# A change to a kernel

A Trainium2 kernel in raw Bass. Each change is traced through the code before it is run; then its result is given, and at the end why.

## The inputs

From the reference program:

~~~python
kernel_name = 'mk_adj_resnorm_d2_adj_r2_100cc3'
~~~

The reference program's inputs, by name, type and shape:

~~~text
x: float32 [8, 1024, 64]
adj: float32 [1024, 1024]
L0_gnn_weight: float32 [320, 64]
L0_gnn_bias: float32 [64]
L1_gnn_Wh: float32 [8, 64, 128]
L1_gnn_bh: float32 [8, 128]
L1_gnn_W_out: float32 [1024, 64]
L1_gnn_b_out: float32 [64]
~~~

## The kernel

This version passes the check below. Parts that the changes do not touch are left out, as marked.

~~~python
from contextlib import ExitStack
import concourse.bass as bass
from concourse import mybir
P = 128
ALU = mybir.AluOpType
ACT = mybir.ActivationFunctionType
F32 = mybir.dt.float32
F32R = mybir.dt.float32r
BF16 = mybir.dt.bfloat16
F8 = mybir.dt.float8e4
I32 = mybir.dt.int32
AX_X = mybir.AxisListType.X
NEG_INF = -1e16
LOWEST = -3e38
FAR = -(2.0 ** 100)
SLOPE = 0.01
# ... lines 17 to 26 stand in the diff
class Memory:
    def __init__(self, nc):
        self.nc = nc
        self.base = (nc.sbuf_base + 63) // 64 * 64
        self.top = self.base
    def here(self, name, shape, dt=F32, size=4):
# ... lines 33 to 35 left out
        at, self.top = self.top, self.top + (n + 31) // 32 * 32
        return self.nc.alloc_sbuf_tensor_at(name, shape, dt, offset=at), at
    def new(self, name, shape, dt=F32, size=4):
        return self.here(name, shape, dt, size)[0]
    def at(self, offset, name, shape, dt=F32):
        return self.nc.alloc_sbuf_tensor_at(name, shape, dt, offset=offset)
def program(nc, x, adj, w0, b0, wh, bh, wout, bout, out):
    B, N, C = x.shape
    H, _, D = wh.shape
    NT = N // P
    assert 2 * C == P and D == P and N == 2 * BANK and B == 8 and H == 8 and NT == 8
    with ExitStack() as ctx:
        def sem(name):
            return ctx.enter_context(nc.semaphore(name))
        x1_dram = nc.dram_tensor("x1_scratch", [B, P, NT * C], F32, kind="Internal").ap()
        mem = Memory(nc)
        graph = mem.new("graph", [P, NT, N])
# ... lines 53 to 61 stand in the diff
        out_bias = mem.new("out_bias", [P, C])
        general = mem.new("general", [P, 1], I32)
        work = mem.top
        prologue(nc, sem, mem, locals())
        mem.top = work
        attention(nc, sem, mem, locals())
# ... lines 68 to 75 stand in the diff
    with ExitStack() as tmp:
        bank = tmp.enter_context(nc.psum_tensor("pro_psum", [P, 8, BANK], F32))
        adj_hi = mem.new("adj_hi", [P, NT, N], F32R)
        adj_lo = mem.new("adj_lo", [P, NT, N], F32R)
        v_hi, v_hi_at = mem.here("v_hi", [P, NT, BC], F32R)
        v_lo, v_lo_at = mem.here("v_lo", [P, NT, BC], F32R)
        x0 = mem.new("x0", [P, NT, BC])
        rows, rows_at = mem.here("rows", [P, 2, B, C])
        sq = mem.new("sq", [P, 2, B, C])
        junk = mem.new("pro_junk", [P, N], BF16, 2)
        bias0 = mem.new("bias0", [P, C])
        stat = mem.new("stat", [P, 2, 4, B])
        half = mem.new("half", [P, B])
        lows = mem.new("lows", [P, NT])
        diag = mem.new("diag", [P, NT])
        lone = mem.new("lone", [P, NT])
        still = mem.new("still", [P, NT])
        bad = mem.new("bad", [P, 8])
        flags = mem.new("flags", [P, 4 * H])
        seen, least, found = (flags[:, k:k + n] for k, n in ((0, H + 2), (H + 2, H + 1), (2 * H + 3, H + 4)))
        u_hi = mem.at(env["turned_at"], "u_hi", [P, NT, BC], F32R)
        u_lo = mem.at(env["turned_at"] + 16 * KB, "u_lo", [P, NT, BC], F32R)
        xt_parts = [mem.at(env["mask_at"], "xt_first", [P, 2, N]), mem.at(rows_at, "xt_last", [P, 2, N])]
        wk = mem.at(env["w_last_at"], "wk", [P, 5, C])
        wbd = mem.at(env["w_last_at"] + 5 * C * 4, "wbd", [P, 3, 2, C])
# ... lines 101 to 115 left out
        s_xtr = sem("p_x_turned")
        s_xtc = sem("p_x_turned_copied")
        s_wbd = sem("p_w_combined")
        s_wtr = sem("p_w_turned")
# ... lines 120 to 126 stand in the diff
        s_u = sem("p_u")
        s_uc = sem("p_u_high")
        s_ud = sem("p_u_low_and_own_part")
# ... lines 130 to 155 left out
        m_banks = bank[:, 6:8, :].rearrange("p a (h k c) -> p (a h) k c", k=2, c=C)
        @block.sync
        def _(sp):
            for t in range(NT):
                sp.dma_start(graph[:, t, :], adj[t * P:(t + 1) * P, :]).then_inc(s_adj[t], 16)
            sp.wait_ge(s_wc, 1)
            for k in range(2):
                sp.dma_start(w_head[k * C:k * C + 1], bh.rearrange("(a h) d -> a h d", a=1)).then_inc(s_wbh, 16)
            sp.wait_ge(s_av, NT)
            sp.dma_start(w_last[:], wout.rearrange("(h d) c -> d h c", d=D)).then_inc(s_wl, 16)
            for t in range(NT):
                sp.wait_ge(s_x1, t + 1)
                sp.dma_start(x1_dram.rearrange("b p (t c) -> p t b c", c=C)[:, t], rows[:, t % 2]
                             ).then_inc(s_st[t % 2], 16)
            for k in range(2):
                sp.wait_ge(s_st[k], 16 * (NT // 2))
            sp.wait_ge(s_wbh, 32)
            sp.wait_ge(s_wl, 16)
        @block.scalar
        def _(act):
            for k in range(2):
                act.dma_start(wk[k * C:(k + 1) * C], w0.rearrange("(k c) o -> c k o", c=C)).then_inc(s_wk, 16)
            for k in range(2):
                act.dma_start(w_head[k * C:(k + 1) * C], wh.rearrange("h c d -> c h d")).then_inc(s_wh, 16)
            for b in range(B):
# ... lines 181 to 185 left out
            act.dma_start(out_bias[:], bout.rearrange("(a c) -> a c", a=1).broadcast_to([P, C])).then_inc(s_b, 16)
            for b in range(NP):
                for t in range(2 * b, 2 * b + 2):
                    act.wait_ge(s_tr, t + 1)
                    nc.scalar.activation(adj_hi[:, :, t * P:(t + 1) * P], adj_banks(t), ACT.Copy).then_inc(s_ahi, 1)
                if b == 0:
                    act.wait_ge(s_wtr, 1)
                    for k in range(2):
                        nc.scalar.activation(w_t[:, :, k, :], bank[:, 4, :].rearrange("p (h c) -> p h c", h=H),
                                             ACT.Copy).then_inc(s_wtc, 1)
                    act.wait_ge(s_m, 1)
                    nc.scalar.activation(m_table[:], m_banks, ACT.Copy).then_inc(s_mhi, 1)
                act.wait_ge(s_xtr, b + 1)
                nc.scalar.activation(xt(b), x_banks(b).rearrange("p t n -> p (t n)"), ACT.Copy).then_inc(s_xtc, 1)
            for t in range(NT):
                act.wait_ge(s_u, t + 1)
                nc.scalar.activation(u_hi[:, t].rearrange("p (b n) -> p b n", b=NP), u_banks(t)[:, :, 1],
                                     ACT.Copy).then_inc(s_uc, 1)
# ... lines 204 to 210 stand in the diff
                wait(act, s_ssq, t - 1)
                nc.scalar.activation(sq[:, t % 2], rows[:, t % 2], ACT.Square).then_inc(s_sq, 1)
        @block.gpsimd
        def _(pool):
            nc.gpsimd.memset(ident[:], 0.0)
            nc.gpsimd.memset(wbd[:], 0.0)
            nc.gpsimd.memset(ones[:], 1.0)
            nc.gpsimd.memset(half[:], -0.5).then_inc(s_blank, 1)
            pool.wait_ge(s_blank, 1)
            nc.gpsimd.affine_select(out=ident[:], in_=ident[:], compare_op=ALU.not_equal, fill=1.0, base=0,
# ... lines 221 to 225 left out
            nc.gpsimd.tensor_tensor(w_head[:], w_head[:], w_first[:], ALU.subtract).then_inc(s_wc, 1)
            pool.wait_ge(s_b, 32)
            for t in range(NT):
                pool.wait_ge(s_ud, t + 1)
                nc.gpsimd.tensor_tensor(x0[:, t].rearrange("p (b c) -> p b c", b=B),
                                        x0[:, t].rearrange("p (b c) -> p b c", b=B),
                                        bias0[:].rearrange("p (a c) -> p a c", a=1).broadcast_to([P, B, C]),
                                        ALU.add).then_inc(s_own, 1)
            for t in range(NT):
                pool.wait_ge(s_sum, t + 1)
                nc.gpsimd.tensor_scalar(stat[:, t % 2, 1], stat[:, t % 2, 0], -1.0 / C, 0.0,
                                        ALU.mult, ALU.add).then_inc(s_lp, 1)
                pool.wait_ge(s_ssq, t + 1)
                nc.gpsimd.tensor_scalar(stat[:, t % 2, 3], stat[:, t % 2, 2], 1.0 / C, EPS,
                                        ALU.mult, ALU.add).then_inc(s_lp, 1)
                pool.wait_ge(s_lp, 3 * t + 2)
                nc.gpsimd.tensor_tensor(stat[:, t % 2, 3], stat[:, t % 2, 3], half[:], ALU.pow).then_inc(s_lp, 1)
                pool.wait_ge(s_gt, t + 1)
                cols = slice(t * P, (t + 1) * P)
                nc.gpsimd.tensor_tensor(turned[:, :, cols], turned[:, :, cols], adj_hi[:, :, cols].bitcast(F32),
                                        ALU.add).then_inc(s_gth, 1)
        @block.vector
        def _(dve):
            dve.wait_ge(s_id, 1)
            nc.vector.tensor_scalar(far[:], ident[:], FAR, None, ALU.mult)
# ... lines 251 to 253 left out
            for k, part in enumerate(diagonal):
                nc.vector.tensor_tensor(wbd[part, 2, k, :], wk[part, 1, :], wk[part, 3, :], ALU.add).then_inc(s_wbd, 1)
                nc.vector.tensor_tensor(wbd[part, 1, k, :], wk[part, 2, :], wk[part, 4, :], ALU.add).then_inc(s_wbd, 1)
            dve.wait_ge(s_wbd, 4)
            for k, part in enumerate(diagonal):
                nc.vector.tensor_tensor(wbd[part, 0, k, :], wk[part, 0, :], wbd[part, 1, k, :],
                                        ALU.subtract).then_inc(s_wbd, 1)
            dve.wait_ge(s_wbd, 6)
            for k, part in enumerate(diagonal):
                nc.vector.tensor_tensor(wbd[part, 1, k, :], wbd[part, 1, k, :], wbd[part, 1, k, :],
                                        ALU.add).then_inc(s_wbd, 1)
            dve.wait_ge(s_wh, 32)
            nc.vector.tensor_reduce(seen[:, 0:H], w_head[:], AX_X, ALU.max).then_inc(s_wabs, 1)
            nc.vector.tensor_reduce(least[:, 0:H], w_head[:], AX_X, ALU.min).then_inc(s_wabs, 1)
            for t in range(NT):
# ... lines 269 to 278 stand in the diff
                nc.vector.tensor_tensor(dst, u_banks(t)[:, :, 0], dst, ALU.add)
                nc.vector.tensor_tensor(u_lo[:, t].rearrange("p (b n) -> p b n", b=NP), u_banks(t)[:, :, 1],
                                        u_hi[:, t].bitcast(F32).rearrange("p (b n) -> p b n", b=NP),
                                        ALU.subtract).then_inc(s_ud, 1)
            for t in range(NT):
                nc.vector.tensor_reduce(lows[:, t:t + 1], graph[:, t, :], AX_X, ALU.min).then_inc(s_bad, 1)
                wait(dve, s_bad, 3 * t)
                nc.vector.scalar_tensor_tensor(out=junk[:], in0=adj_hi[:, t].bitcast(F32), scalar=0.0, in1=graph[:, t],
# ... lines 287 to 289 left out
                nc.vector.scalar_tensor_tensor(out=junk[:, 0:P], in0=graph[:, t, t * P:(t + 1) * P], scalar=1.0,
                                               in1=ident[:], op0=ALU.mult, op1=ALU.mult,
# ... lines 292 to 295 left out
                nc.vector.tensor_tensor(v_lo[:, t], bank[:, t % 2, :], v_hi[:, t].bitcast(F32),
                                        ALU.subtract).then_inc(s_vlo, 1)
            dve.wait_ge(s_wl, 16)
            nc.vector.tensor_reduce(seen[:, H:H + 1], w_last[:].rearrange("p h c -> p (h c)"), AX_X,
                                    ALU.max).then_inc(s_wabs, 1)
            nc.vector.tensor_reduce(least[:, H:H + 1], w_last[:].rearrange("p h c -> p (h c)"), AX_X,
                                    ALU.min).then_inc(s_wabs, 1)
            dve.wait_ge(s_wabs, 4)
            nc.vector.tensor_tensor(seen[:, 0:H + 1], seen[:, 0:H + 1], least, ALU.subtract).then_inc(s_wabs, 1)
            def residual(t):
# ... lines 306 to 310 left out
                nc.vector.tensor_tensor(rows[:, t % 2].rearrange("p b c -> p (b c)"), bank[:, t % 2, :], x0[:, t],
                                        ALU.add).then_inc(s_r, 1)
                dve.wait_ge(s_r, t + 1)
                nc.vector.reduce_sum(stat[:, t % 2, 0], rows[:, t % 2], AX_X).then_inc(s_sum, 1)
            def turn_graph(t):
                cols = slice(t * P, (t + 1) * P)
                nc.vector.scalar_tensor_tensor(out=turned[:, :, cols], in0=adj_hi[:, :, cols].bitcast(F32), scalar=0.0,
                                               in1=adj_lo[:, :, cols].bitcast(F32), op0=ALU.is_equal,
                                               op1=ALU.add).then_inc(s_gt, 1)
                nc.vector.tensor_scalar(mask[:, :, cols], adj_hi[:, :, cols].bitcast(F32), 0.0, None, ALU.is_equal,
                                        saturate=False).then_inc(s_mask, 1)
            def spread(row):
                return row.rearrange("p (b c) -> p b c", c=1).broadcast_to([P, B, C])
            for t in range(NT):
# ... lines 325 to 328 left out
                nc.vector.tensor_tensor(rows[:, k], rows[:, k], spread(stat[:, k, 1]), ALU.add).then_inc(s_cen, 1)
# ... lines 330 to 355 left out
            nc.vector.tensor_copy(general[:], found[:, H + 2:H + 3])
        @block.tensor
        def _(pe):
            pe.wait_ge(s_id, 1)
            for b in range(NP):
                for t in range(2 * b, 2 * b + 2):
# ... lines 362 to 364 left out
                    for j in range(NT):
                        last = nc.tensor.transpose(adj_banks(t)[:, j, :], graph[:, t, j * P:(j + 1) * P], ident[:])
                    last.then_inc(s_tr, 1)
                if b == 0:
                    pe.wait_ge(s_wh, 32)
                    for h in range(H):
                        last = nc.tensor.transpose(bank[:, 4, h * C:(h + 1) * C], w_head[0:C, h, :], ident[0:C, 0:C])
                    last.then_inc(s_wtr, 1)
                    pe.wait_ge(s_wtc, 2)
                    for h in range(H):
                        wt = w_t[:, h].rearrange("p k c -> p (k c)")
                        last = nc.tensor.matmul(m_banks[:, h].rearrange("p k c -> p (k c)"), wt, wt,
                                                start=True, stop=True)
# ... lines 378 to 384 stand in the diff
                    last = nc.tensor.transpose(x_banks(b)[:, t, :], x0[:, t, b * P:(b + 1) * P], ident[:])
                last.then_inc(s_xtr, 1)
            pe.wait_ge(s_wbd, 8)
            pe.wait_ge(s_xtc, NP)
            pe.wait_ge(s_alo, NT)
            for t in range(NT):
                if t >= 2:
                    pe.wait_ge(s_ud, t - 1)
                for b in range(NP):
                    last = nc.tensor.matmul(bank[:, 4 * (t % 2) + b, 0:4 * C], xt(b)[:, t * P:(t + 1) * P],
                                            wbd[:, 0:2].rearrange("p k b c -> p (k b c)"), start=True, stop=True)
                last.then_inc(s_u, 1)
            pe.wait_ge(s_ud, NT)
            def adj_product(t, hi, lo, fresh):
                cols = slice(t * P, (t + 1) * P)
                for j in range(NT):
# ... lines 401 to 410 left out
                    last = nc.tensor.matmul(bank[:, t % 2, :], adj_lo[:, j, cols], hi[:, j, :], start=False,
                                            stop=(j == NT - 1))
                last.then_inc(s_av, 1)
# ... lines 414 to 421 left out
            pe.wait_ge(s_seen, 1)
            pe.wait_ge(s_wabs, 5)
            nc.tensor.matmul(bank[:, 2, 0:H + 2], ones[:], seen, start=True, stop=True).then_inc(s_found, 1)
# ... lines 425 to 432 stand in the diff
    TILES = JOBS * NT
    END = (JOBS + 5) * NT
    max_dram = nc.dram_tensor("max_scratch", [2, N], F32, kind="Internal").ap()
    sum_dram = nc.dram_tensor("sum_scratch", [2, 2, BANK], F32, kind="Internal").ap()
    h_dram = nc.dram_tensor("h_scratch", [B, P, BANK], F32, kind="Internal").ap()
    with ExitStack() as ctx:
        def ps(name, shape):
            return ctx.enter_context(nc.psum_tensor(name, shape, F32))
        scores = ps("scores", [P, 2, N])
        mixed = ps("mixed", [P, BANK])
# ... lines 443 to 461 stand in the diff
        fin = mem.at(acted_at, "fin", [P, NT, C])
# ... lines 463 to 479 stand in the diff
        s_mst = sem("max_stored")
        s_mxb = [sem(f"max_spread{k}") for k in range(2)]
        s_sub = sem("shifted")
# ... lines 483 to 486 left out
        s_sb = sem("sum_spread")
        s_rc = sem("recip_ready")
        s_norm = sem("mixed_normalised")
# ... lines 490 to 504 stand in the diff
        s_x1 = sem("x1_b_loaded")
        s_fd = sem("fin_steps_dve")
        s_fq = sem("fin_squares")
# ... lines 508 to 512 left out
        def group(j):
            return j // H if j < HEADS else B + j - HEADS
        def job_after(n):
            return (n + 1) * H if n < B else HEADS + n - B + 1
        def half(a):
            return slice(a * BANK, (a + 1) * BANK)
        def part(a):
            return slice(a * C, (a + 1) * C)
        def place(g):
            return ring[:, g % RING]
        def spread(row):
            return row.rearrange("p (t c) -> p t c", c=1).broadcast_to([P, NT, C])
        def is_head(q):
            return 0 <= q < HEADS
        def is_out(q):
            return HEADS <= q < JOBS
        block = ctx.enter_context(nc.Block())
        @block.sync
        def _(sp):
# ... lines 532 to 538 stand in the diff
                    sp.dma_start(max_dram[j % 2].rearrange("(t p) -> p t", p=P), row_max[:, j % 2]).then_inc(s_mst, 16)
                sp.wait_ge(s_mst, 16 * (j + 1))
                wait(sp, s_sub, NT * (j - 1))
                sp.dma_start(max_b[:, j % 2], max_dram[j % 2].rearrange("(k n) -> k n", k=1).broadcast_to([P, N])
                             ).then_inc(s_mxb[j % 2], 16)
            def spread_sum(q):
                sp.wait_ge(s_mev, q + 1)
                wait(sp, s_norm, q)
                wait(sp, s_sb, 32 * (q - 1))
                for a in range(2):
                    sp.dma_start(sum_dram[q % 2, a:a + 1], mixed_s[a * C:a * C + 1, q % 2]).then_inc(s_sst, 16)
                sp.wait_ge(s_sst, 32 * (q + 1))
# ... lines 551 to 556 stand in the diff
                if t == 0 and j < HEADS - H and j % H == 5:
# ... lines 558 to 576 stand in the diff
                if t == 7 and is_out(j - 4):
                    i = j - 4 - HEADS
                    sp.wait_ge(s_fz, i + 1)
                    sp.dma_start(out[i].rearrange("(t p) c -> p t c", p=P), y_out).then_inc(s_store, 16)
# ... lines 581 to 615 stand in the diff
                last.then_inc(s_sc, 1)
            def mix_tile(g):
                j, t = g // NT, g % NT
                n = group(j)
                if t == 0:
                    if is_head(j - 1):
                        pe.wait_ge(s_mev, j)
                    if is_out(j - 1):
                        pe.wait_ge(s_on, j - HEADS)
                    if j < HEADS:
                        pe.wait_ge(s_one, n + 1)
                    else:
# ... lines 628 to 634 stand in the diff
                        last = nc.tensor.matmul(extra[part(a), :], ones[:, 0:C], place(g)[:, half(a)],
                                                start=(t == 0), stop=(t == NT - 1))
                last.then_inc(s_mix, 1)
# ... lines 638 to 646 stand in the diff
                last.then_inc(s_post, 1)
# ... lines 648 to 686 stand in the diff
                j, t = g // NT, g % NT
                if g < TILES:
                    scores_tile(g)
                if is_head(j - 3) and t == 5:
                    head_product(j - 3)
                if is_out(j - 3) and t == 5:
# ... lines 693 to 721 stand in the diff
            def copy_mixed(q):
                act.wait_ge(s_mix, NT * (q + 1))
                wait(act, s_norm, q - 1)
                nc.scalar.activation(mixed_s[:, q % 2], mixed[:], ACT.Copy).then_inc(s_mev, 1)
            def leaky(q):
                act.wait_ge(s_post, q + 1)
                wait(act, s_out1, q)
                both = small[:].rearrange("p a n -> p (a n)")
                nc.scalar.activation(acted[:, 0], both, ACT.Relu)
                nc.scalar.activation(acted[:, 1], both, ACT.Relu, scale=-SLOPE).then_inc(s_act, 1)
            def h_rows(i):
# ... lines 733 to 772 stand in the diff
                if is_out(j - 4) and t == 2:
                    i = j - 4 - HEADS
                    act.wait_ge(s_fd, 3 * i + 3)
                    nc.scalar.activation(fin[:], fin2[:], ACT.Square).then_inc(s_fq, 1)
        @block.gpsimd
        def _(pool):
# ... lines 779 to 786 stand in the diff
                if g % NT == 0:
                    pool.wait_ge(s_mxb[j % 2], 16 * (j // 2 + 1))
                nc.gpsimd.tensor_tensor(place(g), place(g), max_b[:, j % 2], ALU.subtract).then_inc(s_sub, 1)
            put_ones(0)
            for g in range(END):
                j, t = g // NT, g % NT
                if 0 <= g - LAG_SUB < TILES:
                    shift_tile(g - LAG_SUB)
                if j % H == H - 1 and j < HEADS - H and t == 0:
                    put_ones(j // H + 1)
                if is_out(j - 4):
                    i = j - 4 - HEADS
                    if t == 0:
                        pool.wait_ge(s_fs, 2 * i + 1)
                        nc.gpsimd.tensor_scalar(stat[:, 1], stat[:, 0], -1.0 / C, 0.0, ALU.mult,
                                                ALU.add).then_inc(s_fp, 1)
                    if t == 4:
                        pool.wait_ge(s_fs, 2 * i + 2)
                        nc.gpsimd.tensor_scalar(stat[:, 3], stat[:, 2], 1.0 / C, EPS, ALU.mult,
                                                ALU.add).then_inc(s_fp, 1)
                        pool.wait_ge(s_fp, 3 * i + 2)
# ... lines 808 to 821 stand in the diff
                dve.wait_ge(s_rc, q + 1)
# ... lines 823 to 840 stand in the diff
                wait(dve, s_on, i)
                nc.vector.reciprocal(sum_b[:], extra[:]).then_inc(s_rc, 1)
                dve.wait_ge(s_rc, HEADS + i + 1)
                if i == 0:
                    dve.wait_ge(s_post, HEADS)
                wait(dve, s_row, i)
                nc.vector.tensor_tensor(mixed_n[:], mixed[:], sum_b[:], ALU.mult).then_inc(s_on, 1)
            def final_step(i, step):
                if step == 0:
                    dve.wait_ge(s_row, i + 1)
                    dve.wait_ge(s_out1, HEADS)
                    wait(dve, s_fs, 2 * i)
                    nc.vector.tensor_tensor(fin[:].rearrange("p (a k) c -> p a k c", a=2),
                                            small[:, 0].rearrange("p (k a c) -> p a k c", a=2, c=C),
                                            out_bias[:].rearrange("p (a k c) -> p a k c", a=1, k=1
                                                                  ).broadcast_to([P, 2, NT // 2, C]),
                                            ALU.add).then_inc(s_fin, 1)
                elif step == 1:
                    dve.wait_ge(s_fin, i + 1)
                    wait(dve, s_fz, i)
# ... lines 861 to 864 left out
                    nc.vector.tensor_tensor(fin2[:], fin2[:], x1_b, ALU.add).then_inc(s_fd, 1)
                    dve.wait_ge(s_fd, 3 * i + 2)
                    nc.vector.reduce_sum(stat[:, 0], fin2[:], AX_X).then_inc(s_fs, 1)
                elif step == 2:
                    dve.wait_ge(s_fp, 3 * i + 1)
                    nc.vector.tensor_tensor(fin2[:], fin2[:], spread(stat[:, 1]), ALU.add).then_inc(s_fd, 1)
# ... lines 871 to 873 left out
                else:
                    dve.wait_ge(s_fp, 3 * i + 3)
                    wait(dve, s_store, 16 * i)
                    nc.vector.tensor_tensor(y_out, fin2[:], spread(stat[:, 3]), ALU.mult).then_inc(s_fz, 1)
            def pipeline(general_graph):
                if general_graph:
                    for t in range(NT):
                        nc.vector.scalar_tensor_tensor(out=turned[:, t], in0=mask[:, t], scalar=-1.0, in1=turned[:, t],
                                                       op0=ALU.mult, op1=ALU.add).then_inc(s_gen, 1)
                    dve.wait_ge(s_gen, NT)
                    nc.vector.tensor_scalar(mask[:], mask[:], 0.0, None, ALU.mult,
# ... lines 885 to 889 left out
                def gate(g):
                    j, t = g // NT, g % NT
                    dve.wait_ge(s_sc, g + 1)
                    if t == 0:
                        wait(dve, s_mst, 16 * (j - 1))
                    if not general_graph:
                        wait(dve, s_a, g)
                        nc.vector.tensor_tensor_reduce(
                            out=junk[:], in0=scores[:, g % 2], in1=graph[:, t], scale=1.0, scalar=LOWEST,
                            op0=ALU.mult, op1=ALU.max, accum_out=row_max[:, j % 2, t:t + 1]).then_inc(s_a, 1)
                        wait(dve, s_mix, g - RING + 1)
                        nc.vector.tensor_tensor(place(g), scores[:, g % 2], turned[:, t], ALU.mult).then_inc(s_b, 1)
                        return
                    wait(dve, s_mix, g - RING + 1)
                    wait(dve, s_b, g)
                    nc.vector.tensor_tensor(place(g), scores[:, g % 2], graph[:, t], ALU.mult).then_inc(s_gen, 1)
                    dve.wait_ge(s_gen, steps(g) + 1)
                    nc.vector.tensor_scalar(junk[:], place(g), 0.0, None, ALU.is_equal).then_inc(s_gen, 1)
                    dve.wait_ge(s_gen, steps(g) + 2)
                    nc.vector.scalar_tensor_tensor(out=place(g), in0=junk[:], scalar=NEG_INF, in1=place(g),
                                                   op0=ALU.mult, op1=ALU.add).then_inc(s_gen, 1)
                    dve.wait_ge(s_gen, steps(g) + 3)
                    nc.vector.tensor_reduce(row_max[:, j % 2, t:t + 1], place(g), AX_X, ALU.max).then_inc(s_a, 1)
                    dve.wait_ge(s_a, g + 1)
                    nc.vector.tensor_tensor(place(g), scores[:, g % 2], turned[:, t], ALU.mult).then_inc(s_gen, 1)
                    dve.wait_ge(s_gen, steps(g) + 4)
                    nc.vector.tensor_scalar(junk[:], place(g), 0.0, None, ALU.is_equal).then_inc(s_gen, 1)
                    dve.wait_ge(s_gen, steps(g) + 5)
                    nc.vector.scalar_tensor_tensor(out=place(g), in0=junk[:], scalar=NEG_INF, in1=place(g),
                                                   op0=ALU.mult, op1=ALU.add).then_inc(s_b, 1)
                for g in range(END):
# ... lines 921 to 949 stand in the diff
                pipeline(False)
            with dve.Else():
                pipeline(True)
# ... lines 953 to 968 left out
~~~

## The check

Each version is built for the chip and then run in the instruction-level simulator with its race detector on. The run must end, and the outputs must be finite and agree with the reference within bounds. A version can fail by a data race, a semaphore race, a deadlock, NaN or inf, wrong values, a read of memory that it has not written, or a refusal by the build. The simulator fills memory that was never written with NaN and refuses most reads of bytes that still belong to an earlier tile.

## Change 1, to the kernel above

~~~diff
--- before.py
+++ after.py
@@ -17,10 +17,10 @@
 EPS = 1e-5
 BANK = 512
 KB = 1024
-RING = 14
-LAG_SUB = 11
-LAG_EXP = 12
-LAG_MIX = 13
+RING = 16
+LAG_SUB = 12
+LAG_EXP = 13
+LAG_MIX = 14
 def wait(eng, sem, value):
     if value > 0:
         eng.wait_ge(sem, value)
@@ -53,9 +53,9 @@
         turned, turned_at = mem.here("graph_turned", [P, NT, N])
         mask, mask_at = mem.here("mask", [P, NT, N], F8, 1)
         w_head = mem.new("w_head", [P, H, D])
-        m_table = mem.new("m_table", [P, H, 2, C], F32R)
+        m_table = mem.new("m_table", [P, H, 2, C])
         w_last, w_last_at = mem.here("w_last", [P, H, C])
-        sel = mem.new("sel", [P, 2, P])
+        mem.top = w_last_at + 4 * C * 11
         ident = mem.new("ident", [P, P])
         far = mem.new("far", [P, P], BF16, 2)
         ones = mem.new("ones", [P, P])
@@ -68,8 +68,8 @@
 def prologue(nc, sem, mem, env):
     x, adj, w0, b0, wh, bh, wout, bout = (env[k] for k in ("x", "adj", "w0", "b0", "wh", "bh", "wout", "bout"))
     B, N, C, H, D, NT = (env[k] for k in ("B", "N", "C", "H", "D", "NT"))
-    graph, turned, mask, w_head, m_table, w_last, sel, ident, far, ones, out_bias, general, x1_dram = (
-        env[k] for k in ("graph", "turned", "mask", "w_head", "m_table", "w_last", "sel", "ident", "far",
+    graph, turned, mask, w_head, m_table, w_last, ident, far, ones, out_bias, general, x1_dram = (
+        env[k] for k in ("graph", "turned", "mask", "w_head", "m_table", "w_last", "ident", "far",
                          "ones", "out_bias", "general", "x1_dram"))
     BC = B * C
     NP = B // 2
@@ -120,7 +120,6 @@
         s_wtc = sem("p_w_turned_copied")
         s_m = sem("p_m")
         s_mhi = sem("p_m_high")
-        s_mlo = sem("p_m_low")
         s_wc = sem("p_w_centred")
         s_wbh = sem("p_head_bias")
         s_wabs = sem("p_w_largest")
@@ -204,7 +203,7 @@
             for t in range(NT):
                 act.wait_ge(s_av, t + 1)
                 if t == NT - 2:
-                    act.wait_ge(s_mlo, 1)
+                    act.wait_ge(s_mhi, 1)
                 nc.scalar.activation(v_hi[:, t], bank[:, t % 2, :], ACT.Copy).then_inc(s_vhi, 1)
             for t in range(NT):
                 act.wait_ge(s_cen, t + 1)
@@ -269,10 +268,6 @@
                 dve.wait_ge(s_ahi, t + 1)
                 nc.vector.tensor_tensor(adj_lo[:, :, t * P:(t + 1) * P], adj_banks(t),
                                         adj_hi[:, :, t * P:(t + 1) * P].bitcast(F32), ALU.subtract).then_inc(s_alo, 1)
-                if t == 1:
-                    dve.wait_ge(s_mhi, 1)
-                    nc.vector.tensor_tensor(m_table[C:P], m_banks[C:P], m_table[C:P].bitcast(F32),
-                                            ALU.subtract).then_inc(s_mlo, 1)
             for t in range(NT):
                 dve.wait_ge(s_uc, t + 1)
                 dst = x0[:, t].rearrange("p (b n) -> p b n", b=NP)
@@ -378,7 +373,7 @@
                     last.then_inc(s_m, 1)
                 pe.wait_ge(s_x[b], 32)
                 if b == 1:
-                    pe.wait_ge(s_mlo, 1)
+                    pe.wait_ge(s_mhi, 1)
                 if b >= 2:
                     pe.wait_ge(s_xtc, b - 1)
                 for t in range(NT):
@@ -425,8 +420,8 @@
 def attention(nc, sem, mem, env):
     out = env["out"]
     B, N, C, H, D, NT = (env[k] for k in ("B", "N", "C", "H", "D", "NT"))
-    graph, turned, mask, w_head, m_table, w_last, sel, ident, far, ones, out_bias, general, x1_dram = (
-        env[k] for k in ("graph", "turned", "mask", "w_head", "m_table", "w_last", "sel", "ident", "far",
+    graph, turned, mask, w_head, m_table, w_last, ident, far, ones, out_bias, general, x1_dram = (
+        env[k] for k in ("graph", "turned", "mask", "w_head", "m_table", "w_last", "ident", "far",
                          "ones", "out_bias", "general", "x1_dram"))
     HEADS = B * H
     JOBS = HEADS + B
@@ -443,19 +438,17 @@
         small = ps("small", [P, 2, BANK])
         extra = ps("extra", [P, BANK])
         ring = mem.new("ring", [P, RING, N])
-        x_hi = mem.new("x_hi", [P, 2, N], F32R)
-        x_lo = mem.new("x_lo", [P, 2, N], F32R)
-        y = mem.new("y", [P, 2, N], F32R)
+        x_turned = mem.new("x_turned", [P, 2, BANK])
+        y = mem.new("y", [P, 2, N])
         max_b = mem.new("max_b", [P, 2, N])
         junk = mem.new("junk", [P, N], BF16, 2)
-        x_rows = mem.new("x_rows", [P, 4, NT, C])
+        x_rows = mem.new("x_rows", [P, 4, NT // 2, 2, C])
         mixed_s = mem.new("mixed_s", [P, 2, BANK])
         mixed_n = mem.new("mixed_n", [P, BANK])
         acted, acted_at = mem.here("acted", [P, 2, N])
         w_neg = mem.new("w_neg", [P, H, C])
         sum_b = mem.new("sum_b", [P, BANK])
-        h_acc = mem.new("h_acc", [P, 2, BANK])
-        h_in = mem.new("h_in", [P, BANK])
+        h_acc = mem.new("h_acc", [P, BANK])
         row_max = mem.new("row_max", [P, 2, NT])
         stat = mem.new("fstat", [P, 4, NT])
         consts = mem.new("consts", [P, NT])
@@ -463,17 +456,14 @@
         fin2 = mem.at(acted_at + 2 * KB, "fin2", [P, NT, C])
         x1_b, y_out = (mixed_s[:, k].rearrange("p (t c) -> p t c", c=C) for k in range(2))
         s_graph = sem("graph_parts_ready")
-        s_sel = sem("sel_ready")
         s_neg = sem("w_neg_ready")
         s_const = sem("consts_ready")
         s_xr = sem("x_rows_loaded")
         s_xt = sem("x_turned")
-        s_xh = sem("x_high")
-        s_xl = sem("x_low")
+        s_xc = sem("x_turned_copied")
         s_one = sem("x_rows_ones")
         s_yp = sem("y_product")
-        s_yh = sem("y_high")
-        s_yl = sem("y_low")
+        s_yc = sem("y_ready")
         s_sc = sem("scores_ready")
         s_a = sem("row_max_ready")
         s_b = sem("gated_ready")
@@ -490,15 +480,13 @@
         s_post = sem("head_product")
         s_act = sem("head_acted")
         s_out1 = sem("last_product")
-        s_acc = sem("h_accumulated")
+        s_acc = sem("h_last_accumulated")
+        s_hc = sem("h_copied")
         s_hst = sem("h_stored")
         s_hin = sem("h_loaded")
+        s_hy = sem("h_as_y_loaded")
         s_ht = sem("h_turned")
         s_hr = sem("h_rows_ready")
-        s_hp = sem("h_spread")
-        s_hh = sem("h_high")
-        s_hx = sem("h_low")
-        s_hy = sem("h_parts_ready")
         s_on = sem("out_normalised")
         s_row = sem("out_rows")
         s_fin = sem("fin_ready")
@@ -532,7 +520,9 @@
             def load_rows(n):
                 if n >= 4:
                     sp.wait_ge(s_mix, NT * job_after(n - 4))
-                sp.dma_start(x_rows[:, n % 4].rearrange("p t c -> p (t c)"), x1_dram[n]).then_inc(s_xr, 16)
+                for a in range(2):
+                    sp.dma_start(x_rows[:, n % 4, :, a],
+                                 x1_dram[n].rearrange("p (a k c) -> p a k c", a=2, c=C)[:, a]).then_inc(s_xr, 16)
             def spread_max(j):
                 sp.wait_ge(s_a, NT * (j + 1))
                 with nc.allow_non_contiguous_dma(reason="1024 numbers"):
@@ -551,6 +541,15 @@
                 for a in range(2):
                     sp.dma_start(sum_b[part(a)], sum_dram[q % 2, a:a + 1].broadcast_to([C, BANK])
                                  ).then_inc(s_sb, 16)
+            def load_h(i):
+                n, j = B + i, HEADS + i
+                sp.wait_ge(s_hst, 16 * (i + 1))
+                sp.wait_ge(s_sc, NT * job_after(n - 2))
+                sp.dma_start(x_turned[:, n % 2], h_dram[i]).then_inc(s_hin, 16)
+                sp.wait_ge(s_sc, NT * (j - 1))
+                for k in range(2):
+                    for a in range(2):
+                        sp.dma_start(y[part(k), j % 2, half(a)], h_dram[i, part(a)]).then_inc(s_hy, 16)
             load_rows(0)
             for g in range(END):
                 j, t = g // NT, g % NT
@@ -558,19 +557,19 @@
                     load_rows(j // H + 1)
                 if t == 1 and j >= H + 3 and (j - H - 3) % H == 0 and (j - H - 3) // H < B:
                     b = (j - H - 3) // H
-                    sp.wait_ge(s_acc, H * (b + 1))
-                    sp.dma_start(h_dram[b], h_acc[:, b % 2]).then_inc(s_hst, 16)
-                if t == 2 and 0 <= j - (HEADS - 2) < B:
-                    i = j - (HEADS - 2)
-                    sp.wait_ge(s_hst, 16 * (i + 1))
-                    wait(sp, s_hp, i)
-                    sp.dma_start(h_in[:], h_dram[i]).then_inc(s_hin, 16)
+                    if b < B - 1:
+                        sp.wait_ge(s_hc, b + 1)
+                    else:
+                        sp.wait_ge(s_acc, H)
+                    sp.dma_start(h_dram[b], h_acc[:]).then_inc(s_hst, 16)
+                if t == 0 and is_out(j + 1):
+                    load_h(j + 1 - HEADS)
                 if t == 3 and is_out(j - 3):
                     i = j - 3 - HEADS
                     sp.wait_ge(s_norm, HEADS)
                     wait(sp, s_fd, 3 * i - 1)
                     sp.dma_start(x1_b.rearrange("p t c -> p (t c)"), x1_dram[i]).then_inc(s_x1, 16)
-                if t == 5 and is_head(j - 2):
+                if t == 6 and is_head(j - 2):
                     spread_sum(j - 2)
                 if t == 7 and j < JOBS:
                     spread_max(j)
@@ -581,35 +580,34 @@
             sp.wait_ge(s_store, 16 * B)
         @block.tensor
         def _(pe):
-            def x_turn(n, a):
-                pe.wait_ge(s_xr, 16 * (n + 1))
-                wait(pe, s_xl, 2 * n + a)
-                for i in range(NT // 2):
-                    for e in range(2):
-                        last = nc.tensor.matmul(extra[part(e), i * P:(i + 1) * P], x_rows[:, n % 4, a * NT // 2 + i, :],
-                                                ident[:], start=True, stop=True)
+            def x_turn(n):
+                pe.wait_ge(s_xr, 32 * (n + 1))
+                wait(pe, s_yc, H * n - 1)
+                for k in range(NT // 2):
+                    last = nc.tensor.transpose(small[:, 1, k * P:(k + 1) * P], x_rows[:, n % 4, k].rearrange("p a c -> p (a c)"),
+                                               ident[:])
                 last.then_inc(s_xt, 1)
             def y_product(j):
-                n = group(j)
-                pe.wait_ge(s_xl, 2 * (n + 1))
-                wait(pe, s_acc, j - 4)
-                lhs = m_table[:, j % H].rearrange("p k c -> p (k c)")
+                n, q = group(j), j - 5
+                pe.wait_ge(s_xc, n + 1)
+                wait(pe, s_act, q + 1)
+                wait(pe, s_acc, q + 1 - (HEADS - H))
                 for a in range(2):
-                    nc.tensor.matmul(small[:, a], lhs, x_hi[:, n % 2, half(a)], start=True, stop=False)
-                    last = nc.tensor.matmul(small[:, a], lhs, x_lo[:, n % 2, half(a)], start=False, stop=True)
+                    last = nc.tensor.matmul(small[:, a], m_table[part(a), j % H].rearrange("p k c -> p (k c)"),
+                                            x_turned[part(a), n % 2], start=True, stop=True)
                 last.then_inc(s_yp, 1)
             def scores_tile(g):
                 j, t = g // NT, g % NT
                 n = group(j)
                 if t == 0 and j < HEADS:
-                    pe.wait_ge(s_yl, j + 1)
+                    pe.wait_ge(s_yc, j + 1)
                 if t == 0 and j >= HEADS:
-                    pe.wait_ge(s_hy, j - HEADS + 1)
+                    pe.wait_ge(s_hin, 16 * (j - HEADS + 1))
+                    pe.wait_ge(s_hy, 64 * (j - HEADS + 1))
                 wait(pe, s_b, g - 1)
-                lhs = y[:, j % 2, t * P:(t + 1) * P]
                 for a in range(2):
-                    nc.tensor.matmul(scores[:, g % 2, half(a)], lhs, x_hi[:, n % 2, half(a)], start=True, stop=False)
-                    nc.tensor.matmul(scores[:, g % 2, half(a)], lhs, x_lo[:, n % 2, half(a)], start=False, stop=False)
+                    nc.tensor.matmul(scores[:, g % 2, half(a)], y[part(a), j % 2, t * P:(t + 1) * P],
+                                     x_turned[part(a), n % 2], start=True, stop=False)
                 for a in range(2):
                     last = nc.tensor.matmul(scores[:, g % 2, half(a)], far[:], mask[:, t, half(a)],
                                             start=False, stop=True)
@@ -628,7 +626,7 @@
                         pe.wait_ge(s_hr, j - HEADS + 1)
                 pe.wait_ge(s_exp, g + 1)
                 for a in range(2):
-                    last = nc.tensor.matmul(mixed[part(a), :], x_rows[:, n % 4, t, :], place(g)[:, half(a)],
+                    last = nc.tensor.matmul(mixed[part(a), :], x_rows[:, n % 4, t % (NT // 2), t // (NT // 2)], place(g)[:, half(a)],
                                             start=(t == 0), stop=(t == NT - 1))
                 if j >= HEADS:
                     for a in range(2):
@@ -638,9 +636,10 @@
             def head_product(q):
                 pe.wait_ge(s_norm, q + 1)
                 if q + 4 < HEADS:
-                    pe.wait_ge(s_yl, q + 5)
+                    pe.wait_ge(s_yc, q + 5)
+                    pe.wait_ge(s_xc, min((q + 5) // H + 1, B))
                 else:
-                    pe.wait_ge(s_hy, q + 5 - HEADS)
+                    pe.wait_ge(s_hr, q + 5 - HEADS)
                 for a in range(2):
                     last = nc.tensor.matmul(small[:, a], w_head[part(a), q % H, :], mixed_n[part(a), :],
                                             start=True, stop=True)
@@ -648,39 +647,36 @@
             def last_product(q):
                 pe.wait_ge(s_act, q + 1)
                 pe.wait_ge(s_neg, 1)
+                b, h = q // H, q % H
+                total, first, end = small[:, 0], True, True
+                if b < B - 1:
+                    total, first, end = extra[:], h == 0, h == H - 1
+                    if first:
+                        wait(pe, s_hc, b)
                 for a in range(2):
-                    nc.tensor.matmul(small[part(a), 0, :], w_last[:, q % H, :], acted[:, 0, half(a)],
-                                     start=True, stop=False)
+                    nc.tensor.matmul(total[part(a)], w_last[:, h, :], acted[:, 0, half(a)], start=first, stop=False)
                 for a in range(2):
-                    last = nc.tensor.matmul(small[part(a), 0, :], w_neg[:, q % H, :], acted[:, 1, half(a)],
-                                            start=False, stop=True)
+                    last = nc.tensor.matmul(total[part(a)], w_neg[:, h, :], acted[:, 1, half(a)], start=False, stop=end)
                 last.then_inc(s_out1, 1)
             def h_turn(i):
                 pe.wait_ge(s_hin, 16 * (i + 1))
                 q = HEADS + i - 5
                 if is_head(q):
-                    pe.wait_ge(s_acc, q + 1)
+                    pe.wait_ge(s_acc, q + 1 - (HEADS - H))
                 else:
                     pe.wait_ge(s_fin, q - HEADS + 1)
                 for k in range(NT // 2):
-                    last = nc.tensor.transpose(small[:, 0, k * P:(k + 1) * P], h_in[:, k * P:(k + 1) * P],
-                                               ident[:])
+                    last = nc.tensor.transpose(small[:, 0, k * P:(k + 1) * P],
+                                               x_turned[:, (B + i) % 2, k * P:(k + 1) * P], ident[:])
                 last.then_inc(s_ht, 1)
-            def h_spread(i):
-                pe.wait_ge(s_hr, i + 1)
-                pe.wait_ge(s_sel, 1)
-                for a in range(2):
-                    last = nc.tensor.matmul(small[:, a], sel[:, a], h_in[:], start=True, stop=True)
-                last.then_inc(s_hp, 1)
             def out_rows(i):
                 pe.wait_ge(s_on, i + 1)
-                wait(pe, s_hy, min(i + 5, B))
+                wait(pe, s_hr, min(i + 5, B))
                 wait(pe, s_fin, i)
                 for k in range(NT // 2):
                     last = nc.tensor.transpose(small[:, 0, k * P:(k + 1) * P], mixed_n[:, k * P:(k + 1) * P], ident[:])
                 last.then_inc(s_row, 1)
-            for a in range(2):
-                x_turn(0, a)
+            x_turn(0)
             y_product(0)
             pe.wait_ge(s_graph, 1)
             for g in range(END):
@@ -693,29 +689,29 @@
                     out_rows(j - 3 - HEADS)
                 if 0 <= g - LAG_MIX < TILES:
                     mix_tile(g - LAG_MIX)
-                if j % H == H - 2 and j < HEADS - H and t in (0, 4):
-                    x_turn(j // H + 1, t // 4)
-                if is_head(j + 1):
-                    if t == 1:
-                        y_product(j + 1)
-                if is_out(j + 1):
-                    if t == 0:
-                        h_turn(j + 1 - HEADS)
-                    if t == 1:
-                        h_spread(j + 1 - HEADS)
+                if is_head(j + 1) and t == 1:
+                    y_product(j + 1)
+                if j % H == H - 2 and j < HEADS - H and t == 3:
+                    x_turn(j // H + 1)
+                if is_out(j + 1) and t == 2:
+                    h_turn(j + 1 - HEADS)
                 if is_head(j - 3) and t == 7:
                     last_product(j - 3)
         @block.scalar
         def _(act):
-            def x_high(n, a):
-                act.wait_ge(s_xt, 2 * n + a + 1)
+            def x_copy(n):
+                act.wait_ge(s_xt, n + 1)
                 if n >= 2:
                     act.wait_ge(s_sc, NT * job_after(n - 2))
-                nc.scalar.activation(x_hi[:, n % 2, half(a)], extra[:], ACT.Copy).then_inc(s_xh, 1)
-            def y_high(j):
+                nc.scalar.activation(x_turned[:, n % 2], small[:, 1], ACT.Copy).then_inc(s_xc, 1)
+            def y_copy(j):
                 act.wait_ge(s_yp, j + 1)
                 wait(act, s_sc, NT * (j - 1))
-                nc.scalar.activation(y[:, j % 2], small[:].rearrange("p a n -> p (a n)"), ACT.Copy).then_inc(s_yh, 1)
+                nc.scalar.activation(y[:, j % 2], small[:].rearrange("p a n -> p (a n)"), ACT.Copy).then_inc(s_yc, 1)
+            def h_copy(b):
+                act.wait_ge(s_out1, H * (b + 1))
+                wait(act, s_hst, 16 * b)
+                nc.scalar.activation(h_acc[:], extra[:], ACT.Copy).then_inc(s_hc, 1)
             def exp_tile(g):
                 act.wait_ge(s_sub, g + 1)
                 nc.scalar.activation(place(g), place(g), ACT.Exp).then_inc(s_exp, 1)
@@ -733,40 +729,23 @@
                 n = B + i
                 act.wait_ge(s_ht, i + 1)
                 act.wait_ge(s_mix, NT * job_after(n - 4))
-                nc.scalar.activation(x_rows[:, n % 4].rearrange("p (a k) c -> p k a c", a=2),
-                                     small[:, 0].rearrange("p (k a c) -> p k a c", a=2, c=C),
+                nc.scalar.activation(x_rows[:, n % 4].rearrange("p k a c -> p (k a c)"), small[:, 0],
                                      ACT.Copy).then_inc(s_hr, 1)
-            def h_high(i):
-                n = B + i
-                act.wait_ge(s_hp, i + 1)
-                act.wait_ge(s_sc, NT * job_after(n - 2))
-                nc.scalar.activation(x_hi[:, n % 2], small[:].rearrange("p a n -> p (a n)"), ACT.Copy).then_inc(s_hh, 1)
-            def h_parts(i):
-                j = HEADS + i
-                act.wait_ge(s_hx, i + 1)
-                act.wait_ge(s_sc, NT * (j - 1))
-                nc.scalar.activation(y[0:C, j % 2], x_hi[0:C, i % 2].bitcast(F32), ACT.Copy)
-                nc.scalar.activation(y[C:P, j % 2], x_lo[C:P, i % 2].bitcast(F32), ACT.Copy).then_inc(s_hy, 1)
-            for a in range(2):
-                x_high(0, a)
-            y_high(0)
+            x_copy(0)
+            y_copy(0)
             for g in range(END):
                 j, t = g // NT, g % NT
                 if 0 <= g - LAG_EXP < TILES:
                     exp_tile(g - LAG_EXP)
-                if j % H == H - 2 and j < HEADS - H and t in (1, 5):
-                    x_high(j // H + 1, t // 4)
-                if is_head(j + 1):
-                    if t == 2:
-                        y_high(j + 1)
-                if is_out(j + 1):
-                    if t == 0:
-                        h_rows(j + 1 - HEADS)
-                    if t == 2:
-                        h_high(j + 1 - HEADS)
-                    if t == 4:
-                        h_parts(j + 1 - HEADS)
-                if is_head(j - 2) and t == 5:
+                if is_head(j - 4) and j % H == 3 and t == 0 and j - 4 < HEADS - H:
+                    h_copy(j // H - 1)
+                if is_head(j + 1) and t == 2:
+                    y_copy(j + 1)
+                if j % H == H - 2 and j < HEADS - H and t == 4:
+                    x_copy(j // H + 1)
+                if is_out(j + 1) and t == 3:
+                    h_rows(j + 1 - HEADS)
+                if is_head(j - 2) and t == 6:
                     copy_mixed(j - 2)
                 if is_head(j - 3) and t == 6:
                     leaky(j - 3)
@@ -779,8 +758,8 @@
             nc.gpsimd.memset(consts[:], -0.5).then_inc(s_const, 1)
             pool.wait_ge(s_const, 1)
             def put_ones(n):
-                pool.wait_ge(s_xt, 2 * n + 2)
-                nc.gpsimd.memset(x_rows[:, n % 4, :, 0:1], 1.0).then_inc(s_one, 1)
+                pool.wait_ge(s_xt, n + 1)
+                nc.gpsimd.memset(x_rows[:, n % 4, :, :, 0:1], 1.0).then_inc(s_one, 1)
             def shift_tile(g):
                 j = g // NT
                 pool.wait_ge(s_b, g + 1)
@@ -808,14 +787,6 @@
                         nc.gpsimd.tensor_tensor(stat[:, 3], stat[:, 3], consts[:], ALU.pow).then_inc(s_fp, 1)
         @block.vector
         def _(dve):
-            def x_low(n, a):
-                dve.wait_ge(s_xh, 2 * n + a + 1)
-                nc.vector.tensor_tensor(x_lo[:, n % 2, half(a)], extra[:], x_hi[:, n % 2, half(a)].bitcast(F32),
-                                        ALU.subtract).then_inc(s_xl, 1)
-            def y_low(j):
-                dve.wait_ge(s_yh, j + 1)
-                nc.vector.tensor_tensor(y[C:P, j % 2], small[C:P].rearrange("p a n -> p (a n)"),
-                                        y[C:P, j % 2].bitcast(F32), ALU.subtract).then_inc(s_yl, 1)
             def normalise(q):
                 dve.wait_ge(s_sb, 32 * (q + 1))
                 nc.vector.reciprocal(sum_b[:], sum_b[:]).then_inc(s_rc, 1)
@@ -823,18 +794,14 @@
                 wait(dve, s_post, q)
                 nc.vector.tensor_tensor(mixed_n[:], mixed_s[:, q % 2], sum_b[:], ALU.mult).then_inc(s_norm, 1)
             def accumulate(q):
-                b, h = q // H, q % H
+                h = q % H
                 dve.wait_ge(s_out1, q + 1)
                 if h == 0:
-                    wait(dve, s_hst, 16 * (b - 1))
-                    nc.vector.tensor_copy(h_acc[:, b % 2], small[:, 0]).then_inc(s_acc, 1)
+                    dve.wait_ge(s_hst, 16 * (B - 1))
+                    nc.vector.tensor_copy(h_acc[:], small[:, 0]).then_inc(s_acc, 1)
                 else:
-                    dve.wait_ge(s_acc, q)
-                    nc.vector.tensor_tensor(h_acc[:, b % 2], small[:, 0], h_acc[:, b % 2], ALU.add).then_inc(s_acc, 1)
-            def h_low(i):
-                dve.wait_ge(s_hh, i + 1)
-                nc.vector.tensor_tensor(x_lo[:, i % 2], small[:].rearrange("p a n -> p (a n)"),
-                                        x_hi[:, i % 2].bitcast(F32), ALU.subtract).then_inc(s_hx, 1)
+                    dve.wait_ge(s_acc, h)
+                    nc.vector.tensor_tensor(h_acc[:], small[:, 0], h_acc[:], ALU.add).then_inc(s_acc, 1)
             def normalise_out(i):
                 dve.wait_ge(s_mix, NT * (HEADS + i + 1))
                 dve.wait_ge(s_norm, HEADS)
@@ -921,29 +888,16 @@
                     j, t = g // NT, g % NT
                     if g < TILES:
                         gate(g)
-                    if j % H == H - 2 and j < HEADS - H and t in (2, 6):
-                        x_low(j // H + 1, t // 4)
-                    if is_head(j + 1) and t == 3:
-                        y_low(j + 1)
-                    if is_out(j + 1) and t == 3:
-                        h_low(j + 1 - HEADS)
-                    if is_head(j - 4) and t == 0:
+                    if HEADS - H <= j - 4 < HEADS and t == 0:
                         accumulate(j - 4)
-                    if is_head(j - 3) and t == 1:
+                    if is_head(j - 3) and t == 2:
                         normalise(j - 3)
-                    if is_out(j - 2) and t == 5:
+                    if is_out(j - 2) and t == 6:
                         normalise_out(j - 2 - HEADS)
                     if is_out(j - 3) and t == 6:
                         final_step(j - 3 - HEADS, 0)
                     if is_out(j - 4) and t in (0, 1, 3, 7):
                         final_step(j - 4 - HEADS, {0: 1, 1: 2, 3: 3, 7: 4}[t])
-            for a in range(2):
-                x_low(0, a)
-            y_low(0)
-            for k in range(2):
-                for i in range(2):
-                    last = nc.vector.tensor_copy(sel[:, k, part(i)], ident[:, part(k)])
-            last.then_inc(s_sel, 1)
             nc.vector.tensor_scalar(w_neg[:], w_last[:], -1.0, None, ALU.mult).then_inc(s_neg, 1)
             flag = dve.value_load(general[0:1, 0:1], min_val=0, max_val=1)
             with dve.If(flag == 0):
~~~

### Trace

1. The hunks, in order.
   - RING 14→16; LAG_SUB, LAG_EXP and LAG_MIX become 12, 13, 14.
   - `m_table` becomes F32. `sel` goes, and `mem.top` moves to `w_last_at + 2816`.
   - Prologue: `s_mlo` and the low half of `m_table` go; waits move to `s_mhi`.
   - Attention buffers: `x_turned` replaces `x_hi`/`x_lo`, `y` is F32, `x_rows` is `[P,4,4,2,C]`, `h_acc` is single, `h_in` goes.
   - Semaphores: `s_xc`, `s_yc`, `s_hc`; `s_hy` now counts DMAs.
   - SP: `load_rows` is two DMAs; new `load_h`; the h store waits on `s_hc` or `s_acc`.
   - PE: `x_turn` transposes into `small[:, 1]`; row-split `y_product` and scores; `last_product` accumulates in `extra` for b < 7; `h_turn` reads `x_turned`.
   - ACT: `x_copy`, `y_copy`, `h_copy`, one-piece `h_rows`. Pool: `put_ones`. DVE: low-part work goes and slots shift.

2. Space. The ring adds 8 KiB. The x/y buffers fall from 24 to 12 KiB, `h_acc`/`h_in` shed 4 KiB, `sel` sheds 1 KiB and the gap adds 768 B, so the attention part shrinks. `wk` needs 5·64·4 = 1280 B and `wbd` 3·2·64·4 = 1536 B, together 2816 B, exactly the reserved span, so `ident` is not overlaid. PSUM remains 4 + 1 + 2 + 1 = 8 banks.

3. `m_table`. ACT copies all 128 partitions of `m_banks`. The product `wt`ᵀ`wt` has the doubled (k c) on both sides, so each partition half holds the same table in both column halves. The removed DVE subtract was the other reader of `m_banks`; `s_mhi` now covers the only one. PE at b = 1 and ACT at t = 6 wait for it.

4. Layout. `x1_dram` is p (a k c), tile t = 4a + k. The transpose of `x_rows[:, n % 4, k]` puts (a c) on partitions and token p at column 128k + p. Thus `x_turned[part(a)]` holds tokens of half a. `y_product` uses K = 64 at partition 0 or 64 and writes bank a of `small` with both partition halves equal. Scores use the matching halves, with separate banks for the two row positions. `mix_tile` reads k = t % 4, a = t // 4, the right tile.

5. Could the two DMAs of `load_rows` confuse `s_xr`? `x_turn(0)` waits 32. `load_rows(1)` is issued at j = 5, after SP passed `spread_max(0)`, which needs scores and hence the first wait. Later groups repeat this, so the counts are unambiguous.

6. Ring lags. `gate(g)` waits for `s_mix` ≥ g−15, whose last tile is g−16; PE mixes that at trip g−2. Job q's last tile 8q+7 is mixed at trip 8q+21, which is j = q+2, t = 5; `copy_mixed` sits at t = 6, `normalise` at the next job's t = 2, `head_product` at t = 5. No cycle appears.

7. `small` is now shared by `x_turn` too. `y_product(J)` at trip J−1, t = 1 follows `head_product(J-5)`. It waits for `s_act` ≥ J−4, which is `leaky(J-5)`. In the last group, `s_acc` ≥ q+1−56 covers `accumulate(q)`. Both prior readers are covered.

8. `head_product(q)` at j = q+3 overwrites both banks. `s_yc` ≥ q+5 is `y_copy(q+4)`, the copy of this job's product. After an `x_turn`, at j = 6: q = 3, min(8//8+1, 8) = 2, and `x_copy(1)` brings `s_xc` to 2. This side is closed.

9. What protects `x_turn` from the product before it? The wait is `wait(pe, s_yc, H * n - 1)`. For n = 0 the value is −1, and nothing precedes. For n = 1, the call is at j = 6, t = 3, g = 51, value 7. PE issued `y_product(7)` at j = 6, t = 1, g = 49. `y_copy(J)` raises `s_yc` to J+1, since `y_copy(0)` gives 1. So 7 means `y_copy(6)` is done; `y_copy(7)`, which reads `small[:]` whole, gives 8. The wait is one short. For n = 2 it asks for 15 against 16; for n = 7, 55 against 56.

10. Does another wait order `y_copy(7)` before the transposes? ACT places it at g = 50, after `exp_tile(37)`. At g = 51 PE runs `scores_tile(51)` (`s_b` ≥ 50, from `gate(49)`) and `mix_tile(37)` (`s_exp` ≥ 38, from `exp_tile(37)`). That exp is in front of `y_copy(7)` on ACT, so its completion says nothing about the copy. From other engines, `gate(49)` needs only `s_mix` ≥ 34 and `s_sc` ≥ 50. `head_product(2)` at j = 5 asked for `s_yc` ≥ 7 only. `s_xr` ≥ 64 comes from DMAs issued at j = 5. `put_ones(1)` follows `x_turn(1)` itself. Nothing reaches back to `y_copy(7)`.

11. The consequence: ACT may read `small[:, 1]`, half of y for job 7, while PE transposes x into that same bank and all quadrants. The Trainium skill's PSUM page states that a TensorE write and a ScalarE read of one bank × quadrant collide, with no arbitration. If the copy is late, y also takes x values. The exp wait even tends to bring the two close in time: both become ready around the end of `exp_tile(37)`.

12. Remaining places. `extra`: `h_copy(b)` waits `s_out1` ≥ 8(b+1), and the next group's first product waits `s_hc` ≥ b+1. `h_acc` reuse waits `s_hst` ≥ 16b, and `accumulate(56)` waits for 112. `load_h` waits on the scores readers of `x_turned` and y, and `h_turn` waits on `s_hin`. The h loads for i = 7 come at j = 70, after the store at j = 67. These close.

13. Weighing: build, space, layout and progress show no fault. The `x_turn` wait lacks one count in each of seven groups, with no indirect edge found. The forecast is an unordered PE write against an ACT read of `small[:, 1]`, first at j = 6, reported by the race detector before outputs are compared.

Verdict before the run: it fails with a data race (chance of passing: 6 in 100).

### Result

The version failed with a data race.

~~~text
PsumBankConflict: PSUM bank conflict (core 0): PE WRITE(small) and the earlier Activation READ(small) both use PSUM bank 6, partitions 0-31, and nothing orders them: the earlier instruction is Activation instruction #111 and engine PE is only synchronized with Activation instructions through #110.
Prior Instruction I-8425 : ACT Activation wait:S[scores_ready]>=48 out=[dt.float32@y_1208_set+1024:[[2048, 128], [1, 1024]]] in=[dt.float32@small_set:[[1024, 128], [1, 1024]], 0, 1, 0] func=ActivationFunctionType.Copy  update:S[y_ready]++1
Current Instruction I-2691 :  PE Matmult wait:S[y_ready]>=7 out=[dt.float32@small_set+512:[[1024, 128], [1, 128]]] in=[dt.float32@ident_55_set:[[128, 128], [1, 128]], dt.float32@x_rows_1211_set+512:[[2048, 128], [1, 128]]] start_tensor_calc=True stop_tensor_calc=True is_transpose=True tile_size=(128, 128) tile_position=(0, 0) 
~~~

## Trying a fix

Step 9 found it: I-2691 is `x_turn(1)` waiting `s_yc` for 7, and I-8425, Activation #111, is `y_copy(7)`, whose increment makes 8. The wait needs `H * n`. The same slip hits `s_hy`: `load_h(i + 1)` can increment before PE's wait for load i; one more `s_sc` orders it.

~~~diff
--- before.py
+++ after.py
@@ -547,5 +547,5 @@
                 sp.wait_ge(s_sc, NT * job_after(n - 2))
                 sp.dma_start(x_turned[:, n % 2], h_dram[i]).then_inc(s_hin, 16)
-                sp.wait_ge(s_sc, NT * (j - 1))
+                sp.wait_ge(s_sc, NT * (j - 1) + 1)
                 for k in range(2):
                     for a in range(2):
@@ -583,5 +583,5 @@
             def x_turn(n):
                 pe.wait_ge(s_xr, 32 * (n + 1))
-                wait(pe, s_yc, H * n - 1)
+                wait(pe, s_yc, H * n)
                 for k in range(NT // 2):
                     last = nc.tensor.transpose(small[:, 1, k * P:(k + 1) * P], x_rows[:, n % 4, k].rearrange("p a c -> p (a c)"),
~~~

With `H * n`, `x_turn(1)` follows `y_copy(7)`, and that copy depends only on earlier PE work, so no cycle forms; n = 0 still skips the wait. The extra `s_sc` count puts each new `s_hy` increment behind the first scores tile of the previous job, whose wait is then over; that tile needs nothing SP issues later. Space is unchanged. The remaining risk is a hidden fault in the rewritten output stage or in left-out lines. Chance of passing: 80 in 100.

The patched version passed the check.

The pass confirms `H * n`, which cures the race. The second hunk, not tested alone and so not proven, delays the `y` loads until the previous job's first scores tile. It is not "The same slip": the old `s_sc` wait was enough for the bytes of `y`, and no fault of `s_hy` was shown. "that copy depends only on earlier PE work" is false, because it also stands behind `exp_tile(37)` and thus Pool's shift; no cycle results. The patched version was not run on a chip.

## Why change 1 failed

The rule, from the Trainium skill's PSUM page: a TensorE write and a ScalarE read in one bank × quadrant collide without arbitration, so the copy must end first. Before the change `x_turn` wrote `extra`, behind `s_xl`, and never met y in `small`. On a chip an overlap would raise `PSUM_COLLISION` and spoil y, and a late copy would take x values (not run).

The trace in hindsight. Steps 9 and 10 decided it, and both hold: the wait is one count short, and no exp, gate or DMA wait orders the copy indirectly. The patched version's pass also settles, for the simulator, space, layout, ring lags and the reuse of `extra` and `h_acc`. Step 5 checked the counts of `s_xr`, but step 12 did not ask the same of `s_hy`. The failing run stopped earlier and says nothing of it. Steps 9 and 10 and the two patched waits can be checked without the left-out lines.

To carry over. When a change gives a PSUM bank a second kind of user, count which increment of the semaphore marks the end of the last read before each new write. A copy for job j that raises the count to j + 1 needs a wait for j + 1, or for something ordered after that copy, and the completion of an earlier instruction on the reading engine does not stand in for it.
